# Four-layer graph network with residual layer normalization over sorted edges

A Trainium2 kernel in Tile, and a series of changes to it. Each change is traced through the code, then its result is given.

The kernel puts 200,000 edges, sorted by destination, on 125 partitions and forms segment sums and maxima with VectorE scans, after GpSimd gathers of the source rows. Layer 1 walks 200 blocks of 1000 edges in two halves of 128 channels, which makes `NU` = 400 units; unit u passes through `widen`, `front` and `back`, and `finish` joins the two units of a block. TensorE turns, widens and reduces through PSUM, VectorE runs the softmax scans with a running maximum, ScalarE does `Exp` and `Ln`, and GpSimd does two products per unit. Inside `tc.manual_schedule()` the units overlap in written order, and rotating buffers in the pools `l1i` and `l1w` let a slot be written again once its readers are done. All SBUF pools open at one time share the about 208 KiB of a partition that remain beside the DMA-descriptor scratch.

## The inputs

The reference program's inputs, by name, type and shape:

~~~text
x: float32 [6250, 16]
src: int32 [200000]
dst: int32 [200000]
edge_attr_16: float32 [200000, 16]
edge_weight: float32 [200000]
edge_weight1: float32 [200000, 1]
L1_gnn_W_msg: float32 [16, 256]
L1_gnn_b_msg: float32 [256]
L1_gnn_W_attn: float32 [16, 256]
L1_gnn_b_attn: float32 [256]
L2_gnn_W: float32 [16, 16]
L2_gnn_b: float32 [16]
L3_gnn_eps1: float32 []
L3_gnn_w1a: float32 [16, 16]
L3_gnn_b1a: float32 [16]
L3_gnn_w1b: float32 [16, 16]
L3_gnn_b1b: float32 [16]
L3_gnn_eps2: float32 []
L3_gnn_w2a: float32 [16, 16]
L3_gnn_b2a: float32 [16]
L3_gnn_w2b: float32 [16, 16]
L3_gnn_b2b: float32 [16]
~~~

## The kernel

This version passes the check below.

~~~python
from contextlib import ExitStack
import concourse.bass as bass
import concourse.tile as tile
from concourse import mybir
from concourse.masks import make_identity
from concourse._compat import with_exitstack
F32 = mybir.dt.float32
BF16 = mybir.dt.bfloat16
I32 = mybir.dt.int32
AF = mybir.ActivationFunctionType
OP = mybir.AluOpType
AX = mybir.AxisListType
PSUM = bass.MemoryType.PSUM
DRAM = bass.MemoryType.DRAM
N, E, D = 6250, 200000, 16
P = 125
J = E // P
NJ = N // P
JB = 200
NB = J // JB
K1 = 8
BE = P * K1
NBLK = E // BE
HC = BE // 2
GN = 5
NG = NJ // GN
BIG = 1.0e38
EPS = 1e-5
@with_exitstack
def tile_gnn_resnorm(ctx: ExitStack, tc: tile.TileContext, a: dict, out: bass.AP):
    nc = tc.nc
    consts = ctx.enter_context(tc.tile_pool(name="consts", bufs=1))
    node = ctx.enter_context(tc.tile_pool(name="node", bufs=1))
    dram = ctx.enter_context(tc.tile_pool(name="dram", bufs=1, space=DRAM))
    ident = consts.tile([128, 128], F32, name="ident")
    make_identity(nc, ident)
    eps_t = consts.tile([P, 1], F32, name="eps_t")
    nc.vector.memset(eps_t, EPS)
    src = consts.tile([P, J], I32, name="src")
    nc.sync.dma_start(src, a["src"].rearrange("(p j) -> p j", j=J))
    x_cur = node.tile([P, NJ, D], F32, name="x0")
    nc.sync.dma_start(x_cur, a["x"].rearrange("(p j) f -> p j f", j=NJ))
    def divmod_const(pool, q, r, x, d, w):
        qi = pool.tile([P, w], I32, name="dm_qi")
        t = pool.tile([P, w], F32, name="dm_t")
        qf = pool.tile([P, w], F32, name="dm_q")
        rf = pool.tile([P, w], F32, name="dm_r")
        nc.vector.tensor_scalar(qi, x, 1.0 / d, -(0.5 - 0.5 / d), op0=OP.mult, op1=OP.add)
        nc.vector.tensor_copy(qf, qi)
        nc.vector.scalar_tensor_tensor(rf, qf, -float(d), x, op0=OP.mult, op1=OP.add)
        nc.vector.tensor_scalar(t, rf, 0.0, None, op0=OP.is_lt)
        nc.vector.tensor_sub(qf, qf, t)
        nc.vector.scalar_tensor_tensor(rf, t, float(d), rf, op0=OP.mult, op1=OP.add)
        nc.vector.tensor_scalar(t, rf, float(d), None, op0=OP.is_ge)
        nc.vector.tensor_add(q, qf, t)
        nc.vector.scalar_tensor_tensor(r, t, -float(d), rf, op0=OP.mult, op1=OP.add)
    keep = consts.tile([P, J], F32, name="keep")
    pen = consts.tile([P, J], F32, name="pen")
    pre = consts.tile([P, J], F32, name="pre")
    pen_d = dram.tile([E], F32, name="pen_d")
    pre_d = dram.tile([E, 1], F32, name="pre_d")
    hi = consts.tile([P, J], BF16, name="hi")
    lo = consts.tile([P, J], BF16, name="lo")
    nostart = consts.tile([D + 1, P], F32, name="nostart")
    nostart_pen = consts.tile([D + 1, P], F32, name="nostart_pen")
    idx_end = consts.tile([P, NJ], I32, name="idx_end")
    idx_part = consts.tile([P, NJ], I32, name="idx_part")
    some = consts.tile([P, NJ], F32, name="some")
    none = consts.tile([P, NJ], F32, name="none")
    pre_end = consts.tile([P, NJ, 1], F32, name="pre_end")
    seg = ctx.enter_context(ExitStack())
    sp = seg.enter_context(tc.tile_pool(name="segs", bufs=1))
    pp = seg.enter_context(tc.tile_pool(name="segp", bufs=1, space=PSUM))
    if True:
        dst = sp.tile([P, J + 1], I32, name="dst")
        nc.vector.memset(dst[0:1, 0:1], -1)
        nc.sync.dma_start(dst[0:1, 1:J + 1], a["dst"][0:J].unsqueeze(0))
        nc.sync.dma_start(dst[1:P, :], bass.AP(a["dst"].tensor, a["dst"].offset + J - 1,
                                               [[J, P - 1], [1, J + 1]]))
        nc.vector.tensor_tensor(keep, dst[:, 1:], dst[:, :J], op=OP.is_equal)
        nc.vector.tensor_scalar(pen, keep, -1.0, BIG, op0=OP.add, op1=OP.mult)
        nc.vector.tensor_tensor_scan(pre, keep, keep, 1.0, op0=OP.mult, op1=OP.min)
        nc.sync.dma_start(pen_d.rearrange("(p j) -> p j", j=J), pen)
        nc.sync.dma_start(pre_d.rearrange("(p j) o -> p (j o)", j=J), pre)
        ns = sp.tile([P, D + 1], F32, name="ns")
        nc.vector.tensor_copy(ns, pre[:, J - 1:J].to_broadcast([P, D + 1]))
        ns_ps = pp.tile([D + 1, P], F32, name="ns_ps")
        nc.tensor.transpose(ns_ps, ns, ident[:P, :P])
        nc.vector.tensor_copy(nostart, ns_ps)
        nc.vector.tensor_scalar(nostart_pen, nostart, -1.0, BIG, op0=OP.add, op1=OP.mult)
        W = 400
        for c in range(0, J, W):
            df = sp.tile([P, W], F32, name="df")
            nc.vector.tensor_copy(df, dst[:, 1 + c:1 + c + W])
            divmod_const(sp, hi[:, c:c + W], lo[:, c:c + W], df, NJ, W)
        io = sp.tile([P, P], F32, name="io")
        nc.gpsimd.iota(io, pattern=[[1, P]], base=0, channel_multiplier=0,
                       allow_small_or_imprecise_dtypes=True)
        iob = sp.tile([P, P], BF16, name="iob")
        nc.vector.tensor_copy(iob, io)
        cnt_ps = pp.tile([P, NJ], F32, name="cnt_ps")
        C = 40
        for c in range(0, J, C):
            oh = sp.tile([P, C, P], BF16, name="oh", bufs=2)
            ol = sp.tile([P, C, NJ], BF16, name="ol", bufs=2)
            nc.vector.tensor_tensor(oh, iob.unsqueeze(1).to_broadcast([P, C, P]),
                                    hi[:, c:c + C].unsqueeze(2).to_broadcast([P, C, P]), op=OP.is_equal)
            nc.vector.tensor_tensor(ol, iob[:, :NJ].unsqueeze(1).to_broadcast([P, C, NJ]),
                                    lo[:, c:c + C].unsqueeze(2).to_broadcast([P, C, NJ]), op=OP.is_equal)
            for j in range(C):
                nc.tensor.matmul(cnt_ps, oh[:, j, :], ol[:, j, :], start=(c + j == 0), stop=(c + j == J - 1))
        cnt = sp.tile([P, NJ], F32, name="cnt")
        nc.vector.tensor_copy(cnt, cnt_ps)
        nc.vector.tensor_scalar(some, cnt, 0.0, None, op0=OP.is_gt)
        nc.vector.tensor_scalar(none, cnt, 0.0, None, op0=OP.is_equal)
        run = sp.tile([P, NJ], F32, name="run")
        nc.vector.tensor_tensor_scan(run, cnt, cnt, 0.0, op0=OP.add, op1=OP.bypass)
        upper = sp.tile([P, P], F32, name="upper")
        nc.gpsimd.iota(io, pattern=[[1, P]], base=0, channel_multiplier=-1,
                       allow_small_or_imprecise_dtypes=True)
        nc.vector.tensor_scalar(upper, io, 0.0, None, op0=OP.is_gt)
        off_ps = pp.tile([P, 1], F32, name="off_ps")
        nc.tensor.matmul(off_ps, upper, run[:, NJ - 1:NJ], start=True, stop=True)
        off = sp.tile([P, 1], F32, name="off")
        nc.vector.tensor_copy(off, off_ps)
        end = sp.tile([P, NJ], F32, name="end")
        nc.vector.tensor_scalar(end, run, off, -1.0, op0=OP.add, op1=OP.add)
        nc.vector.tensor_scalar(end, end, 0.0, None, op0=OP.max)
        nc.vector.tensor_copy(idx_end, end)
        pq = sp.tile([P, NJ], F32, name="pq")
        pr = sp.tile([P, NJ], F32, name="pr")
        divmod_const(sp, pq, pr, end, J, NJ)
        nc.vector.tensor_copy(idx_part, pq)
    def gather(dst_ap, table, idx):
        nc.gpsimd.indirect_dma_start(
            out=dst_ap, out_offset=None, in_=table,
            in_offset=bass.IndirectOffsetOnAxis(ap=idx, axis=0))
    def gather_ends(dst_tile, table, idx):
        for j in range(NJ):
            gather(dst_tile[:, j, :], table, idx[:, j:j + 1])
    def layernorm(tmp, dst_ap, y):
        s = tmp.tile([P, NJ], F32, name="ln_s")
        sq = tmp.tile([P, NJ, D], F32, name="ln_sq")
        nc.vector.tensor_reduce(s, y, AX.X, OP.add)
        nc.vector.tensor_scalar(s, s, 1.0 / D, None, op0=OP.mult)
        nc.vector.tensor_sub(y, y, s.unsqueeze(2).to_broadcast([P, NJ, D]))
        nc.vector.tensor_mul(sq, y, y)
        nc.vector.tensor_reduce(s, sq, AX.X, OP.add)
        nc.scalar.activation(s, s, AF.Sqrt, bias=eps_t, scale=1.0 / D)
        nc.vector.reciprocal(s, s)
        nc.vector.tensor_mul(dst_ap, y, s.unsqueeze(2).to_broadcast([P, NJ, D]))
    def edge_scan(tag, table, F, message, is_max):
        rows_d = dram.tile([E, F], F32, name=f"rows_{tag}")
        carry_d = dram.tile([P, F], F32, name=f"carry_{tag}")
        rows_v = rows_d.rearrange("(p j) f -> p j f", j=J)
        with tc.tile_pool(name=f"es_{tag}", bufs=3) as ep, \
                tc.tile_pool(name=f"ec_{tag}", bufs=1) as cp, \
                tc.tile_pool(name=f"eps_{tag}", bufs=1, space=PSUM) as pp:
            prev = None
            for b in range(NB):
                xb = ep.tile([P, JB, F], F32, name="xb")
                for j in range(JB):
                    gather(xb[:, j, :], table, src[:, b * JB + j:b * JB + j + 1])
                message(xb, b)
                sc = ep.tile([P, JB, F], F32, name="sc", bufs=2)
                for f in range(F):
                    if is_max:
                        init = -BIG if prev is None else prev[:, JB - 1, f:f + 1]
                        nc.vector.tensor_tensor_scan(sc[:, :, f], pen[:, b * JB:(b + 1) * JB], xb[:, :, f],
                                                     init, op0=OP.add, op1=OP.max)
                    else:
                        init = 0.0 if prev is None else prev[:, JB - 1, f:f + 1]
                        nc.vector.tensor_tensor_scan(sc[:, :, f], keep[:, b * JB:(b + 1) * JB], xb[:, :, f],
                                                     init, op0=OP.mult, op1=OP.add)
                nc.sync.dma_start(rows_v[:, b * JB:(b + 1) * JB, :], sc)
                prev = sc
            tails_ps = pp.tile([F, P], F32, name="tails_ps")
            tl = cp.tile([P, F], F32, name="tl")
            nc.vector.tensor_copy(tl, prev[:, JB - 1, :])
            nc.tensor.transpose(tails_ps, tl, ident[:P, :P])
            tails = cp.tile([F, P], F32, name="tails")
            nc.vector.tensor_copy(tails, tails_ps)
            car = cp.tile([F, P + 1], F32, name="car")
            nc.vector.memset(car[:, 0:1], -BIG if is_max else 0.0)
            if is_max:
                nc.vector.tensor_tensor_scan(car[:, 1:], nostart_pen[:F], tails, -BIG, op0=OP.add, op1=OP.max)
            else:
                nc.vector.tensor_tensor_scan(car[:, 1:], nostart[:F], tails, 0.0, op0=OP.mult, op1=OP.add)
            car_ps = pp.tile([P, F], F32, name="car_ps")
            nc.tensor.transpose(car_ps, car[:, :P], ident[:F, :F])
            carry = cp.tile([P, F], F32, name="carry")
            nc.vector.tensor_copy(carry, car_ps)
            nc.sync.dma_start(carry_d, carry)
        return rows_d, carry_d
    def at_nodes(tmp, rows_d, carry_d, F, is_max):
        y = tmp.tile([P, NJ, F], F32, name="an_y")
        c = tmp.tile([P, NJ, F], F32, name="an_c")
        gather_ends(y, rows_d, idx_end)
        gather_ends(c, carry_d, idx_part)
        if is_max:
            pe = tmp.tile([P, NJ], F32, name="an_pe")
            nc.vector.tensor_scalar(pe, pre_end.rearrange("p j o -> p (j o)"), -1.0, BIG, op0=OP.add, op1=OP.mult)
            nc.vector.tensor_add(c, c, pe.unsqueeze(2).to_broadcast([P, NJ, F]))
            nc.vector.tensor_max(y, y, c)
        else:
            nc.vector.tensor_mul(c, c, pre_end.to_broadcast([P, NJ, F]))
            nc.vector.tensor_add(y, y, c)
        nc.vector.tensor_mul(y, y, some.unsqueeze(2).to_broadcast([P, NJ, F]))
        return y
    def new_table(t_sb, F, tag):
        t = dram.tile([N, F], F32, name=f"table_{tag}")
        nc.sync.dma_start(t.rearrange("(p j) f -> p j f", j=NJ), t_sb)
        return t
    with tc.tile_pool(name="l0", bufs=1) as lp:
        ew = lp.tile([P, J], F32, name="ew")
        nc.sync.dma_start(ew, a["edge_weight"].rearrange("(p j) -> p j", j=J))
        def tanh_message(xb, b):
            nc.vector.tensor_mul(xb, xb, ew[:, b * JB:(b + 1) * JB].unsqueeze(2).to_broadcast([P, JB, D]))
            nc.scalar.activation(xb, xb, AF.Tanh)
        rows, carry = edge_scan("l0", a["x"], D, tanh_message, False)
        gather_ends(pre_end, pre_d, idx_end)
        y = at_nodes(lp, rows, carry, D, False)
        nc.vector.tensor_add(y, y, x_cur)
        x1 = node.tile([P, NJ, D], F32, name="x1")
        layernorm(lp, x1, y)
        x_cur = x1
    seg.close()
    t1 = new_table(x_cur, D, "x1")
    rows1 = dram.tile([E, D], F32, name="rows_l1")
    with tc.tile_pool(name="l1c", bufs=1) as cp, tc.tile_pool(name="l1i", bufs=3) as ip, \
            tc.tile_pool(name="l1w", bufs=3) as wp, \
            tc.tile_pool(name="l1tr", bufs=2, space=PSUM) as ptr, \
            tc.tile_pool(name="l1mm", bufs=5, space=PSUM) as pmm, \
            tc.tile_pool(name="l1o", bufs=1, space=PSUM) as po:
        src1 = cp.tile([P, NBLK, K1], I32, name="src1")
        nc.sync.dma_start(src1, a["src"].rearrange("(b p k) -> p b k", p=P, k=K1))
        w_m = cp.tile([D, 256], F32, name="w_m")
        w_a = cp.tile([D, 256], F32, name="w_a")
        b_m = cp.tile([128, 2, 1], F32, name="b_m")
        b_a = cp.tile([128, 2, 1], F32, name="b_a")
        nc.sync.dma_start(w_m, a["L1_gnn_W_msg"])
        nc.sync.dma_start(w_a, a["L1_gnn_W_attn"])
        for h in range(2):
            nc.sync.dma_start(b_m[:, h, :], a["L1_gnn_b_msg"][h * 128:(h + 1) * 128].unsqueeze(1))
            nc.sync.dma_start(b_a[:, h, :], a["L1_gnn_b_attn"][h * 128:(h + 1) * 128].unsqueeze(1))
        spread = cp.tile([D, D, D], F32, name="spread")
        nc.vector.tensor_copy(spread, ident[:D, :D].unsqueeze(2).to_broadcast([D, D, D]))
        spread = spread.rearrange("i a o -> i (a o)")
        gath = cp.tile([128, D], F32, name="gath")
        nc.vector.tensor_reduce(gath, ident.rearrange("m (a o) -> m o a", o=D), AX.X, OP.add)
        def load(b):
            e0 = b * BE
            hg = ip.tile([P, K1, D], F32, name="hg", bufs=4)
            for k in range(K1):
                gather(hg[:, k, :], t1, src1[:, b, k:k + 1])
            ef = ip.tile([P, K1, D], F32, name="ef", bufs=4)
            nc.sync.dma_start(ef, a["edge_attr_16"][e0:e0 + BE, :].rearrange("(p k) f -> p k f", k=K1))
            pn = ip.tile([128, BE], F32, name="pn", bufs=4)
            nc.sync.dma_start(pn, pen_d[e0:e0 + BE].partition_broadcast(128))
            return hg, ef, pn
        def turn(hg, ef, pn):
            hT = ip.tile([D, BE], F32, name="hT", bufs=2)
            fT = ip.tile([D, BE], F32, name="fT", bufs=2)
            for g, T in ((hg, hT), (ef, fT)):
                Tv = T.rearrange("f (p k) -> f k p", k=K1)
                for s in range(2):
                    tr = ptr.tile([D, K1 // 2, P], F32, name="tr")
                    for k in range(K1 // 2):
                        nc.tensor.transpose(tr[:, k, :], g[:, s * (K1 // 2) + k, :], ident[:P, :P])
                    nc.scalar.copy(Tv[:, s * (K1 // 2):(s + 1) * (K1 // 2), :], tr)
            return hT, fT, pn
        def widen(h, hT, fT, pn):
            hb = wp.tile([128, BE], F32, name="hb", bufs=2)
            for s in range(2):
                cs = slice(s * HC, (s + 1) * HC)
                hb_ps = pmm.tile([128, HC], F32, name="mm")
                nc.tensor.matmul(hb_ps, spread[:, h * 128:(h + 1) * 128], hT[:, cs], start=True, stop=True)
                nc.scalar.copy(hb[:, cs], hb_ps)
            return hb
        def front(h, hb, hT, fT, pn, before):
            hs = slice(h * 128, (h + 1) * 128)
            e2 = wp.tile([128, BE + 1], F32, name="e2")
            e1 = wp.tile([128, BE], F32, name="e1")
            for s in range(2):
                cs = slice(s * HC, (s + 1) * HC)
                wa_ps = pmm.tile([128, HC], F32, name="mm")
                nc.tensor.matmul(wa_ps, w_a[:, hs], fT[:, cs], start=True, stop=True)
                nc.vector.scalar_tensor_tensor(e2[:, 1 + s * HC:1 + (s + 1) * HC], wa_ps, b_a[:, h, :],
                                               hb[:, cs], op0=OP.add, op1=OP.mult)
                wm_ps = pmm.tile([128, HC], F32, name="mm")
                nc.tensor.matmul(wm_ps, w_m[:, hs], fT[:, cs], start=True, stop=True)
                nc.vector.scalar_tensor_tensor(e1[:, cs], wm_ps, b_m[:, h, :],
                                               hb[:, cs], op0=OP.add, op1=OP.mult)
            U = wp.tile([128, BE], F32, name="U")
            S = wp.tile([128, BE], F32, name="S", bufs=2)
            T = wp.tile([128, BE], F32, name="T", bufs=2)
            if before is None:
                nc.vector.memset(e2[:, 0:1], 0.0)
                init = 0.0
            else:
                nc.vector.tensor_copy(e2[:, 0:1], before[0][:, BE:BE + 1])
                init = before[1][:, BE - 1:BE]
            nc.vector.tensor_tensor_scan(U, e2[:, :BE], pn, init, op0=OP.max, op1=OP.add)
            nc.vector.tensor_sub(S, e2[:, 1:], U)
            nc.vector.tensor_scalar(T, S, 0.0, None, op0=OP.min)
            nc.vector.tensor_scalar(S, S, 0.0, None, op0=OP.max)
            nc.scalar.activation(T, T, AF.Exp)
            nc.scalar.activation(S, S, AF.Exp, scale=-1.0)
            nc.gpsimd.tensor_mul(e1, e1, T)
            return e2, U, S, T, e1
        def back(S, T, e1, before):
            L = wp.tile([128, BE], F32, name="L")
            A = wp.tile([128, BE], F32, name="A")
            R = wp.tile([128, BE], F32, name="R", bufs=6)
            il, ia = (0.0, 0.0) if before is None else (x[:, BE - 1:BE] for x in before)
            nc.vector.tensor_tensor_scan(L, S, T, il, op0=OP.mult, op1=OP.add)
            nc.vector.tensor_tensor_scan(A, S, e1, ia, op0=OP.mult, op1=OP.add)
            nc.scalar.activation(R, L, AF.Ln)
            nc.scalar.activation(R, R, AF.Exp, scale=-1.0)
            nc.gpsimd.tensor_mul(R, R, A)
            return L, A, R
        def finish(b, q):
            o_ps = po.tile([P, K1, D], F32, name="o_ps")
            for k in range(K1):
                for h in range(2):
                    nc.tensor.matmul(o_ps[:, k, :], q[h].rearrange("m (p k) -> m k p", k=K1)[:, k, :], gath,
                                     start=(h == 0), stop=(h == 1))
            o_sb = ip.tile([P, K1, D], F32, name="o_sb")
            nc.scalar.copy(o_sb, o_ps)
            nc.sync.dma_start(rows1[b * BE:(b + 1) * BE, :].rearrange("(p k) f -> p k f", k=K1), o_sb)
        NU = 2 * NBLK
        loaded = {b: load(b) for b in range(2)}
        turned, wide, fronts, backs = {}, {}, {}, {}
        with tc.manual_schedule():
            turned[0] = turn(*loaded.pop(0))
            wide[0] = widen(0, *turned[0])
            nc.scalar.preload_act_table_set("natural_log_exp_and_others")
            for u in range(NU + 3):
                b, h = divmod(u, 2)
                if u < NU:
                    if h == 0 and b + 2 < NBLK:
                        loaded[b + 2] = load(b + 2)
                    if h == 0 and b + 1 < NBLK:
                        turned[b + 1] = turn(*loaded.pop(b + 1))
                    if u + 1 < NU:
                        wide[u + 1] = widen(1 - h, *turned[(u + 1) // 2])
                    before = fronts.pop(u - 2)[:2] if u >= 2 else None
                    fronts[u] = front(h, wide.pop(u), *turned[b], before)
                    if h == 1:
                        turned.pop(b)
                if 1 <= u <= NU:
                    before = backs[u - 3][:2] if u >= 3 else None
                    backs[u - 1] = back(*fronts[u - 1][2:], before)
                if u >= 4 and h == 0:
                    finish(b - 2, (backs.pop(u - 4)[2], backs[u - 3][2]))
                    backs.pop(u - 5, None)
    with tc.tile_pool(name="l1n", bufs=1) as lp:
        y = lp.tile([P, NJ, D], F32, name="y1")
        gather_ends(y, rows1, idx_end)
        nc.vector.tensor_mul(y, y, some.unsqueeze(2).to_broadcast([P, NJ, D]))
        nc.vector.tensor_add(y, y, x_cur)
        x2 = node.tile([P, NJ, D], F32, name="x2")
        layernorm(lp, x2, y)
        x_cur = x2
    t2 = new_table(x_cur, D, "x2")
    G = GN * D
    def block_diagonal(name):
        t = consts.tile([G, G], F32, name=f"bd_{name}")
        nc.vector.memset(t, 0.0)
        for g in range(GN):
            nc.sync.dma_start(t[g * D:(g + 1) * D, g * D:(g + 1) * D], a[name])
        return t
    def row(name):
        t = consts.tile([P, D], F32, name=f"row_{name}")
        nc.sync.dma_start(t, a[name].partition_broadcast(P))
        return t
    def column(name):
        t = consts.tile([G, 1], F32, name=f"col_{name}")
        for g in range(GN):
            nc.sync.dma_start(t[g * D:(g + 1) * D, :], a[name].unsqueeze(1))
        return t
    w2 = block_diagonal("L2_gnn_Wt")
    b2 = row("L2_gnn_b")
    gin_w = []
    for i in (1, 2):
        ep1 = consts.tile([P, 1], F32, name=f"eps_{i}")
        nc.sync.dma_start(ep1, a[f"L3_gnn_eps{i}"].partition_broadcast(P))
        nc.vector.tensor_scalar(ep1, ep1, 1.0, None, op0=OP.add)
        gin_w.append((ep1, block_diagonal(f"L3_gnn_w{i}a"), column(f"L3_gnn_b{i}a"),
                      block_diagonal(f"L3_gnn_w{i}b"), row(f"L3_gnn_b{i}b")))
    def to_columns(tmp, pp, y):
        yT = tmp.tile([G, NG, P], F32, name="yT")
        for g0 in range(0, NG, 4):
            n = min(4, NG - g0)
            tr = pp.tile([G, 4, P], F32, name="ntr")
            for g in range(n):
                nc.tensor.transpose(tr[:, g, :], y[:, (g0 + g) * GN:(g0 + g + 1) * GN, :].rearrange("p j f -> p (j f)"),
                                    ident[:P, :P])
            nc.vector.tensor_copy(yT[:, g0:g0 + n, :], tr[:, :n, :])
        return yT
    def to_nodes(tmp, pp, yT, w, b):
        o = tmp.tile([P, NJ, D], F32, name="tn_o")
        for g0 in range(0, NG, 5):
            ps = pp.tile([P, 5, G], F32, name="tn_ps")
            for g in range(5):
                nc.tensor.matmul(ps[:, g, :], yT[:, g0 + g, :], w, start=True, stop=True)
            nc.vector.tensor_add(o[:, g0 * GN:(g0 + 5) * GN, :], ps.rearrange("p g (j f) -> p (g j) f", f=D),
                                 b.unsqueeze(1).to_broadcast([P, 5 * GN, D]))
        return o
    x3 = node.tile([P, NJ, D + 1], F32, name="x3")
    with tc.tile_pool(name="l2", bufs=1) as lp, tc.tile_pool(name="l2p", bufs=2, space=PSUM) as pp:
        ew1 = lp.tile([P, J], F32, name="ew1")
        nc.sync.dma_start(ew1, a["edge_weight1"].rearrange("(p j) o -> p (j o)", j=J))
        def scaled_message(xb, b):
            nc.vector.tensor_mul(xb, xb, ew1[:, b * JB:(b + 1) * JB].unsqueeze(2).to_broadcast([P, JB, D]))
        rows, carry = edge_scan("l2", t2, D, scaled_message, True)
        y = at_nodes(lp, rows, carry, D, True)
        o = to_nodes(lp, pp, to_columns(lp, pp, y), w2, b2)
        nc.vector.tensor_add(o, o, x_cur)
        layernorm(lp, x3[:, :, :D], o)
        nc.vector.tensor_copy(x3[:, :, D], none)
    t3 = new_table(x3, D + 1, "x3")
    def gin(tag, table, xt, ws, lp, pp):
        ep1, wa, ba, wb, bb = ws
        rows, carry = edge_scan(tag, table, D + 1, lambda xb, b: None, False)
        agg = at_nodes(lp, rows, carry, D + 1, False)
        bad = lp.tile([P, NJ], F32, name="gin_bad")
        nc.vector.tensor_add(bad, agg[:, :, D], xt[:, :, D])
        nc.vector.tensor_scalar(bad, bad, 0.0, None, op0=OP.is_gt)
        z = lp.tile([P, NJ, D], F32, name="gin_z")
        nc.vector.scalar_tensor_tensor(z, xt[:, :, :D], ep1, agg[:, :, :D], op0=OP.mult, op1=OP.add)
        zT = to_columns(lp, pp, z).rearrange("q g p -> q (g p)")
        uT = lp.tile([G, NG, P], F32, name="uT")
        uTf = uT.rearrange("q g p -> q (g p)")
        for c in range(0, NG * P, 500):
            n = min(500, NG * P - c)
            ps = pp.tile([G, 500], F32, name="gin_ps")
            nc.tensor.matmul(ps[:, :n], wa, zT[:, c:c + n], start=True, stop=True)
            nc.scalar.activation(uTf[:, c:c + n], ps[:, :n], AF.Relu, bias=ba)
        return to_nodes(lp, pp, uT, wb, bb), bad
    h3 = node.tile([P, NJ, D + 1], F32, name="h3")
    with tc.tile_pool(name="l3a", bufs=1) as lp, tc.tile_pool(name="l3ap", bufs=2, space=PSUM) as pp:
        o, bad = gin("l3a", t3, x3, gin_w[0], lp, pp)
        nc.vector.tensor_scalar(h3[:, :, :D], o, 0.0, None, op0=OP.max)
        nc.vector.tensor_copy(h3[:, :, D], bad)
    t4 = new_table(h3, D + 1, "h3")
    with tc.tile_pool(name="l3b", bufs=1) as lp, tc.tile_pool(name="l3bp", bufs=2, space=PSUM) as pp:
        o, bad = gin("l3b", t4, h3, gin_w[1], lp, pp)
        m = lp.tile([P, NJ], F32, name="ls_m")
        ex = lp.tile([P, NJ, D], F32, name="ls_ex")
        nc.vector.tensor_reduce(m, o, AX.X, OP.max)
        nc.vector.tensor_sub(o, o, m.unsqueeze(2).to_broadcast([P, NJ, D]))
        nc.scalar.activation(ex, o, AF.Exp)
        nc.vector.tensor_reduce(m, ex, AX.X, OP.add)
        nc.scalar.activation(m, m, AF.Ln)
        nc.vector.tensor_sub(o, o, m.unsqueeze(2).to_broadcast([P, NJ, D]))
        nc.vector.tensor_add(o, o, x3[:, :, :D])
        res = lp.tile([P, NJ, D], F32, name="res")
        layernorm(lp, res, o)
        nc.vector.tensor_scalar(bad, bad, BIG, BIG, op0=OP.mult, op1=OP.mult)
        nc.vector.tensor_sub(bad, bad, bad)
        nc.vector.tensor_add(res, res, bad.unsqueeze(2).to_broadcast([P, NJ, D]))
        nc.sync.dma_start(out.rearrange("(p j) f -> p j f", j=NJ), res)
_INS = ['x', 'src', 'dst', 'edge_attr_16', 'edge_weight', 'edge_weight1',
        'L1_gnn_W_msg', 'L1_gnn_b_msg', 'L1_gnn_W_attn', 'L1_gnn_b_attn', 'L2_gnn_W', 'L2_gnn_b',
        'L3_gnn_eps1', 'L3_gnn_w1a', 'L3_gnn_b1a', 'L3_gnn_w1b', 'L3_gnn_b1b',
        'L3_gnn_eps2', 'L3_gnn_w2a', 'L3_gnn_b2a', 'L3_gnn_w2b', 'L3_gnn_b2b']
def kernel(**inputs):
    import numpy as _np
    import concourse.bacc as _bacc
    from concourse.bass_utils import run_bass_kernel_spmd as _run
    nc = _bacc.Bacc("TRN2", target_bir_lowering=False, num_devices=1)
    arrays, args = {}, {}
    for name in _INS:
        v = _np.asarray(inputs[name])
        if name == 'L2_gnn_W':
            name, v = 'L2_gnn_Wt', v.T
        v = _np.ascontiguousarray(v).reshape(v.shape or (1,))
        arrays[f"in_{name}"] = v
        args[name] = nc.dram_tensor(f"in_{name}", v.shape, mybir.dt.from_np(v.dtype), kind="ExternalInput").ap()
    out = nc.dram_tensor("out_0", (N, D), F32, kind="ExternalOutput").ap()
    with tile.TileContext(nc) as tc:
        tile_gnn_resnorm(tc, args, out)
    r = _run(nc, [arrays], core_ids=[0])
    return r.results[0]["out_0"]
~~~

## The check

Each version is built for the chip and then run in the instruction-level simulator with its race detector on. The run must end, and the outputs must be finite and agree with the reference within bounds. A version can fail by a data race (a PSUM bank conflict among them), a semaphore race, a deadlock, NaN or inf, wrong values, a read of memory that it has not written, or a refusal by the build. The simulator fills memory that was never written with NaN and refuses most reads of bytes that still belong to an earlier tile. Tile gives a tile its slot at its first write; tiles of one tag take their slots in the order in which the code first writes them, while other ready work may be reordered; a deadlock over slots is found when the kernel is built.

## Change 1, to the kernel above

~~~diff
--- before.py
+++ after.py
@@ -292,8 +292,8 @@
                 nc.vector.scalar_tensor_tensor(e1[:, cs], wm_ps, b_m[:, h, :],
                                                hb[:, cs], op0=OP.add, op1=OP.mult)
             U = wp.tile([128, BE], F32, name="U")
-            S = wp.tile([128, BE], F32, name="S", bufs=2)
-            T = wp.tile([128, BE], F32, name="T", bufs=2)
+            S = wp.tile([128, BE], F32, name="S")
+            T = wp.tile([128, BE], F32, name="T")
             if before is None:
                 nc.vector.memset(e2[:, 0:1], 0.0)
                 init = 0.0
~~~

The change drops `bufs=2` from `S` and `T` in `front`, so both take the three buffers of the `l1w` pool. Two things are to be checked: whether every SBUF pool open beside `wp` still fits in a partition with a third `S` and a third `T`, and whether each `S` and `T` slot is rewritten only after `back` and the `e1` multiply have read it.

When `l1w` is entered, `segs` has been closed by `seg.close()`, and `consts`, `node`, `l1c` and `l1i` are open. With each tile padded to 32 bytes per partition and each pool sized for its whole life, `consts` takes 36,608 bytes (`src`, `keep`, `pen` and `pre` 6,400 each, `hi` and `lo` 3,200 each, the rest 4,608). `node` takes 16,448, `l1c` 9,600 and `l1i` 37,632, in all 100,288.

In `l1w` three `e2` buffers are 12,096 bytes. Two `hb`, three each of `e1`, `U`, `S`, `T`, `L` and `A`, and six `R` are 26 buffers of 4,000 bytes. The pool comes to 116,096 and the total to 216,384. The Trainium skill's page "SBUF — State Buffer" leaves 208 KiB, 212,992 bytes, so the sum is at least 3,392 too many.

The order holds: `front(u)` would take the slots of unit u-3, whose `e1` multiply stands in step u-3 and whose `back` stands in step u-2. The pool `l1w` has no place, and the kernel cannot be built.

Verdict: the build refuses it.

Result: the version was refused by the build.

~~~text
ValueError: Not enough space for pool "l1w" with 113.375 kb per partition, max_allocated=0 in MemoryType.SB. There was 109.90625 kb per partition left
  Pool allocated at kernel.py:231
  line 483, in kernel: tile_gnn_resnorm(tc, args, out)
~~~

## Change 2, to the kernel above

~~~diff
--- before.py
+++ after.py
@@ -72,6 +72,8 @@
     sp = seg.enter_context(tc.tile_pool(name="segs", bufs=1))
     pp = seg.enter_context(tc.tile_pool(name="segp", bufs=1, space=PSUM))
     if True:
+        hi = sp.tile([P, J], BF16, name="hi")
+        lo = sp.tile([P, J], BF16, name="lo")
         dst = sp.tile([P, J + 1], I32, name="dst")
         nc.vector.memset(dst[0:1, 0:1], -1)
         nc.sync.dma_start(dst[0:1, 1:J + 1], a["dst"][0:J].unsqueeze(0))
@@ -270,7 +272,7 @@
                     nc.scalar.copy(Tv[:, s * (K1 // 2):(s + 1) * (K1 // 2), :], tr)
             return hT, fT, pn
         def widen(h, hT, fT, pn):
-            hb = wp.tile([128, BE], F32, name="hb", bufs=2)
+            hb = wp.tile([128, BE], F32, name="hb")
             for s in range(2):
                 cs = slice(s * HC, (s + 1) * HC)
                 hb_ps = pmm.tile([128, HC], F32, name="mm")
@@ -292,8 +294,8 @@
                 nc.vector.scalar_tensor_tensor(e1[:, cs], wm_ps, b_m[:, h, :],
                                                hb[:, cs], op0=OP.add, op1=OP.mult)
             U = wp.tile([128, BE], F32, name="U")
-            S = wp.tile([128, BE], F32, name="S", bufs=2)
-            T = wp.tile([128, BE], F32, name="T", bufs=2)
+            S = wp.tile([128, BE], F32, name="S")
+            T = wp.tile([128, BE], F32, name="T")
             if before is None:
                 nc.vector.memset(e2[:, 0:1], 0.0)
                 init = 0.0
@@ -311,7 +313,7 @@
         def back(S, T, e1, before):
             L = wp.tile([128, BE], F32, name="L")
             A = wp.tile([128, BE], F32, name="A")
-            R = wp.tile([128, BE], F32, name="R", bufs=6)
+            R = wp.tile([128, BE], F32, name="R", bufs=4)
             il, ia = (0.0, 0.0) if before is None else (x[:, BE - 1:BE] for x in before)
             nc.vector.tensor_tensor_scan(L, S, T, il, op0=OP.mult, op1=OP.add)
             nc.vector.tensor_tensor_scan(A, S, e1, ia, op0=OP.mult, op1=OP.add)
@@ -332,10 +334,10 @@
         loaded = {b: load(b) for b in range(2)}
         turned, wide, fronts, backs = {}, {}, {}, {}
         with tc.manual_schedule():
+            nc.scalar.preload_act_table_set("natural_log_exp_and_others")
             turned[0] = turn(*loaded.pop(0))
             wide[0] = widen(0, *turned[0])
-            nc.scalar.preload_act_table_set("natural_log_exp_and_others")
-            for u in range(NU + 3):
+            for u in range(NU + 2):
                 b, h = divmod(u, 2)
                 if u < NU:
                     if h == 0 and b + 2 < NBLK:
@@ -351,9 +353,9 @@
                 if 1 <= u <= NU:
                     before = backs[u - 3][:2] if u >= 3 else None
                     backs[u - 1] = back(*fronts[u - 1][2:], before)
-                if u >= 4 and h == 0:
-                    finish(b - 2, (backs.pop(u - 4)[2], backs[u - 3][2]))
-                    backs.pop(u - 5, None)
+                if u >= 3 and h == 1:
+                    finish(b - 1, (backs[u - 3][2], backs[u - 2][2]))
+                    backs.pop(u - 3)
     with tc.tile_pool(name="l1n", bufs=1) as lp:
         y = lp.tile([P, NJ, D], F32, name="y1")
         gather_ends(y, rows1, idx_end)
~~~

The change declares `hi` and `lo` again in `segs`, gives `hb`, `S` and `T` three buffers and `R` four, preloads the activation table earlier, and calls `finish` on odd steps. Two things are to be checked: whether four `R` slots cover every `R` that `finish` has yet to read, and whether the open SBUF pools fit with both declarations of `hi` and `lo` present.

`back(u - 1)` writes `R` of unit u-1 in step u and, with four slots, takes the slot of unit u-5. `finish` stands in odd steps and reads an even unit n in step n+3 and an odd one in step n+2. For n = u-5 these are steps u-2 and u-3, both written before step u, so the wait can be met. `range(NU + 2)` ends at u = 401, where block 199 is finished from units 398 and 399.

`consts`, `node`, `l1c` and `l1i` take 36,608, 16,448, 9,600 and 37,632 bytes, the unused `hi` and `lo` counted. `l1w` has 12,096 for `e2` and 25 buffers of 4,000. The sum is 212,384, under the about 212,800 that a partition offers. The second pair brings `segs` to 51,392; beside `consts`, `node` and the layer 0 pools that makes 185,824.

The preload now precedes the `nc.scalar.copy` calls of `turn` and `widen`. The Trainium skill's page "ScalarE: Activation LUTs" puts copy in every table set, so these copies stay right.

Verdict: it passes the check.

Result: the version passed the check.

## Change 3, on top of change 2

~~~diff
--- before.py
+++ after.py
@@ -72,8 +72,6 @@
     sp = seg.enter_context(tc.tile_pool(name="segs", bufs=1))
     pp = seg.enter_context(tc.tile_pool(name="segp", bufs=1, space=PSUM))
     if True:
-        hi = sp.tile([P, J], BF16, name="hi")
-        lo = sp.tile([P, J], BF16, name="lo")
         dst = sp.tile([P, J + 1], I32, name="dst")
         nc.vector.memset(dst[0:1, 0:1], -1)
         nc.sync.dma_start(dst[0:1, 1:J + 1], a["dst"][0:J].unsqueeze(0))
~~~

The change deletes the `segs` declarations of `hi` and `lo`, so these names refer to the tiles of `consts` again. Two things are to be checked: whether `consts`, holding written `hi` and `lo` to the end, fits in SBUF beside the layer 1 pools, and whether `divmod_const` fills every column of both tiles that the one-hot compares read.

`hi` and `lo` in `consts` are [125, 1600] BF16, 3,200 bytes each, and stay allocated to the end with the rest of that pool's 36,608 bytes. Beside it in layer 1 stand `node` with 16,448, `l1c` with 9,600 and `l1i` with 37,632. `l1w` holds 12,096 bytes of `e2`, 21 buffers of 4,000 for `hb`, `e1`, `U`, `S`, `T`, `L` and `A`, and four for `R`: 112,096. The five pools sum to 212,384, below the about 212,800 bytes that a partition offers. In layer 0, `segs` is down to 44,992 without its pair, so that phase is smaller too.

`for c in range(0, J, W)` runs at c = 0, 400, 800 and 1200 with `W = 400`. Each trip writes `hi[:, c:c + W]` by `nc.vector.tensor_add(q, qf, t)` and `lo[:, c:c + W]` by the last `scalar_tensor_tensor` of `divmod_const`, on all 125 partitions. The compares read 40 slices of 40 columns, 0 to 1599, which are the columns written. The quotients reach 124 and the remainders 49, integers that BF16 holds exactly.

Verdict: it passes the check.

Result: the version passed the check.

## Change 4, on top of change 2

This one passes the check and is taken as given; a later change starts from it.

~~~diff
--- before.py
+++ after.py
@@ -59,8 +59,6 @@
     pre = consts.tile([P, J], F32, name="pre")
     pen_d = dram.tile([E], F32, name="pen_d")
     pre_d = dram.tile([E, 1], F32, name="pre_d")
-    hi = consts.tile([P, J], BF16, name="hi")
-    lo = consts.tile([P, J], BF16, name="lo")
     nostart = consts.tile([D + 1, P], F32, name="nostart")
     nostart_pen = consts.tile([D + 1, P], F32, name="nostart_pen")
     idx_end = consts.tile([P, NJ], I32, name="idx_end")
~~~

## Change 5, to the kernel above

~~~diff
--- before.py
+++ after.py
@@ -270,7 +270,7 @@
                     nc.scalar.copy(Tv[:, s * (K1 // 2):(s + 1) * (K1 // 2), :], tr)
             return hT, fT, pn
         def widen(h, hT, fT, pn):
-            hb = wp.tile([128, BE], F32, name="hb", bufs=2)
+            hb = wp.tile([128, BE], F32, name="hb")
             for s in range(2):
                 cs = slice(s * HC, (s + 1) * HC)
                 hb_ps = pmm.tile([128, HC], F32, name="mm")
@@ -292,8 +292,8 @@
                 nc.vector.scalar_tensor_tensor(e1[:, cs], wm_ps, b_m[:, h, :],
                                                hb[:, cs], op0=OP.add, op1=OP.mult)
             U = wp.tile([128, BE], F32, name="U")
-            S = wp.tile([128, BE], F32, name="S", bufs=2)
-            T = wp.tile([128, BE], F32, name="T", bufs=2)
+            S = wp.tile([128, BE], F32, name="S")
+            T = wp.tile([128, BE], F32, name="T")
             if before is None:
                 nc.vector.memset(e2[:, 0:1], 0.0)
                 init = 0.0
~~~

The change drops `bufs=2` from `hb`, `S` and `T`, so each takes the three buffers of the `l1w` pool. Two things are to be checked: whether three more 1000-column F32 buffers fit in a partition beside `consts`, `node`, `l1c` and `l1i`, and whether each slot of `hb`, `S` and `T` is rewritten only after its last reader in `front` or `back`.

`BE` is 1000, so one buffer of `hb`, `S` or `T` is 4,000 bytes per partition, and each of the three goes from two buffers to three. `l1w` then holds three each of `hb`, `e1`, `U`, `S`, `T`, `L` and `A`, which is 21, and six `R`: 27 buffers, 108,000 bytes. Three `e2` buffers of 1001 columns, padded to 4,032 bytes, add 12,096. The pool needs 120,096.

Open beside it are `consts` with 36,608 bytes (`hi` and `lo` among them), `node` with 16,448, `l1c` with 9,600 and `l1i` with 37,632, together 100,288. That leaves at most 112,704 bytes of the about 208 KiB that a partition offers, and the pool exceeds it by at least 7,392.

Reuse is in order: `widen` in step u takes the `hb` slot of unit u-2, read by `front` in step u-2, and `front(u)` takes the `S` and `T` slots of unit u-3, read by `back` in step u-2. The space for `l1w` is missing, so the build stops there.

Verdict: the build refuses it.

Result: the version was refused by the build.

~~~text
ValueError: Not enough space for pool "l1w" with 117.28125 kb per partition, max_allocated=0 in MemoryType.SB. There was 109.90625 kb per partition left
  Pool allocated at kernel.py:231
  line 483, in kernel: tile_gnn_resnorm(tc, args, out)
~~~

## Change 6, to the kernel above

~~~diff
--- before.py
+++ after.py
@@ -270,7 +270,7 @@
                     nc.scalar.copy(Tv[:, s * (K1 // 2):(s + 1) * (K1 // 2), :], tr)
             return hT, fT, pn
         def widen(h, hT, fT, pn):
-            hb = wp.tile([128, BE], F32, name="hb", bufs=2)
+            hb = wp.tile([128, BE], F32, name="hb")
             for s in range(2):
                 cs = slice(s * HC, (s + 1) * HC)
                 hb_ps = pmm.tile([128, HC], F32, name="mm")
~~~

The change drops `bufs=2` from `hb` in `widen`, so `hb` takes the three buffers of the `l1w` pool. Two things are to be checked: whether one more 1000-column F32 buffer fits in a partition beside every other open SBUF pool, and whether each `hb` slot is refilled by `widen` only after the `front` that reads it has finished both halves.

One `hb` buffer is 1000 F32 columns, 4,000 bytes, and `l1w` now holds three. With 12,096 bytes for `e2`, three each of `hb`, `e1`, `U`, `L` and `A`, two each of `S` and `T`, and six `R`, it has 25 buffers of 4,000 besides `e2`: 112,096 bytes. `consts` takes 36,608, `node` 16,448, `l1c` 9,600 and `l1i` 37,632, together 100,288. The total is 212,384. A partition offers 224 KiB less 16 KiB of DMA-descriptor scratch, about 212,800 bytes, so the declared tiles stay about 400 below it.

In step u `widen` fills `hb` of unit u+1, and with three slots it takes that of unit u-2. The readers of that tile are four `nc.vector.scalar_tensor_tensor` calls in `front(u - 2)`, two for each half `cs`. They stand in step u-2, ahead of the refill by `nc.scalar.copy(hb[:, cs], hb_ps)`, which waits for them. What these reads need, the matmuls of their own step and the copies of step u-3, is written earlier still, so the wait ends.

Verdict: it passes the check.

Result: the version passed the check.

## Change 7, on top of change 3

~~~diff
--- before.py
+++ after.py
@@ -292,8 +292,8 @@
                 nc.vector.scalar_tensor_tensor(e1[:, cs], wm_ps, b_m[:, h, :],
                                                hb[:, cs], op0=OP.add, op1=OP.mult)
             U = wp.tile([128, BE], F32, name="U")
-            S = wp.tile([128, BE], F32, name="S")
-            T = wp.tile([128, BE], F32, name="T")
+            S = wp.tile([128, BE], F32, name="S", bufs=2)
+            T = wp.tile([128, BE], F32, name="T", bufs=2)
             if before is None:
                 nc.vector.memset(e2[:, 0:1], 0.0)
                 init = 0.0
~~~

The change sets `S` and `T` in `front` back to two buffers each, leaving three for `hb` and four for `R`. Two things are to be checked: whether `back` and the `e1` multiply are written ahead of the `front` that reuses their `S` and `T` slots, and whether no engine, running in written order, waits for a slot whose release stands behind it.

With two buffers, `front(u)` takes the `S` and `T` slots of unit u-2. The last readers of those tiles are `nc.gpsimd.tensor_mul(e1, e1, T)` in step u-2 and the `L` and `A` scans of `back`, called as `back(u - 1)` one step after its `front`, so in step u-1. All are written ahead of `nc.vector.tensor_sub(S, e2[:, 1:], U)` of step u. Two tiles of each live at once, units u and u-1, which is the number of slots.

Inside a step the order is `load`, `turn`, `widen`, `front(u)`, `back(u - 1)`, then `finish` in odd steps. `widen` takes the `hb` slot of unit u-2, read in step u-2. `L` and `A` of unit u-1 take the slots of unit u-4, last read as `before` in step u-1. `R` of unit u-1 takes that of unit u-5, read by `finish` in step u-2 or u-3. Each release is written before the write that waits for it, so the earliest unfinished instruction always has what it needs and no circle forms. `l1w` falls to 104,096 bytes and the total to 204,384 of about 212,800.

Verdict: it passes the check.

Result: the version passed the check.

## Change 8, on top of change 4

~~~diff
--- before.py
+++ after.py
@@ -255,12 +255,14 @@
                 gather(hg[:, k, :], t1, src1[:, b, k:k + 1])
             ef = ip.tile([P, K1, D], F32, name="ef", bufs=4)
             nc.sync.dma_start(ef, a["edge_attr_16"][e0:e0 + BE, :].rearrange("(p k) f -> p k f", k=K1))
-            pn = ip.tile([128, BE], F32, name="pn", bufs=4)
-            nc.sync.dma_start(pn, pen_d[e0:e0 + BE].partition_broadcast(128))
-            return hg, ef, pn
-        def turn(hg, ef, pn):
-            hT = ip.tile([D, BE], F32, name="hT", bufs=2)
-            fT = ip.tile([D, BE], F32, name="fT", bufs=2)
+            return hg, ef
+        def load_pen(b):
+            pn = ip.tile([128, BE], F32, name="pn")
+            nc.sync.dma_start(pn, pen_d[b * BE:(b + 1) * BE].partition_broadcast(128))
+            return pn
+        def turn(hg, ef):
+            hT = ip.tile([D, BE], F32, name="hT")
+            fT = ip.tile([D, BE], F32, name="fT")
             for g, T in ((hg, hT), (ef, fT)):
                 Tv = T.rearrange("f (p k) -> f k p", k=K1)
                 for s in range(2):
@@ -268,8 +270,8 @@
                     for k in range(K1 // 2):
                         nc.tensor.transpose(tr[:, k, :], g[:, s * (K1 // 2) + k, :], ident[:P, :P])
                     nc.scalar.copy(Tv[:, s * (K1 // 2):(s + 1) * (K1 // 2), :], tr)
-            return hT, fT, pn
-        def widen(h, hT, fT, pn):
+            return hT, fT
+        def widen(h, hT):
             hb = wp.tile([128, BE], F32, name="hb")
             for s in range(2):
                 cs = slice(s * HC, (s + 1) * HC)
@@ -277,7 +279,7 @@
                 nc.tensor.matmul(hb_ps, spread[:, h * 128:(h + 1) * 128], hT[:, cs], start=True, stop=True)
                 nc.scalar.copy(hb[:, cs], hb_ps)
             return hb
-        def front(h, hb, hT, fT, pn, before):
+        def front(h, hb, fT, pn, before):
             hs = slice(h * 128, (h + 1) * 128)
             e2 = wp.tile([128, BE + 1], F32, name="e2")
             e1 = wp.tile([128, BE], F32, name="e1")
@@ -308,52 +310,60 @@
             nc.scalar.activation(S, S, AF.Exp, scale=-1.0)
             nc.gpsimd.tensor_mul(e1, e1, T)
             return e2, U, S, T, e1
-        def back(S, T, e1, before):
+        def back(S, T, e1, before, other):
             L = wp.tile([128, BE], F32, name="L")
             A = wp.tile([128, BE], F32, name="A")
-            R = wp.tile([128, BE], F32, name="R", bufs=4)
+            R = wp.tile([128, BE], F32, name="R", bufs=5)
             il, ia = (0.0, 0.0) if before is None else (x[:, BE - 1:BE] for x in before)
             nc.vector.tensor_tensor_scan(L, S, T, il, op0=OP.mult, op1=OP.add)
             nc.vector.tensor_tensor_scan(A, S, e1, ia, op0=OP.mult, op1=OP.add)
             nc.scalar.activation(R, L, AF.Ln)
             nc.scalar.activation(R, R, AF.Exp, scale=-1.0)
             nc.gpsimd.tensor_mul(R, R, A)
+            if other is not None:
+                nc.gpsimd.tensor_add(R, R, other)
             return L, A, R
         def finish(b, q):
+            qv = q.rearrange("m (p k) -> m k p", k=K1)
             o_ps = po.tile([P, K1, D], F32, name="o_ps")
             for k in range(K1):
-                for h in range(2):
-                    nc.tensor.matmul(o_ps[:, k, :], q[h].rearrange("m (p k) -> m k p", k=K1)[:, k, :], gath,
-                                     start=(h == 0), stop=(h == 1))
+                nc.tensor.matmul(o_ps[:, k, :], qv[:, k, :], gath, start=True, stop=True)
             o_sb = ip.tile([P, K1, D], F32, name="o_sb")
             nc.scalar.copy(o_sb, o_ps)
             nc.sync.dma_start(rows1[b * BE:(b + 1) * BE, :].rearrange("(p k) f -> p k f", k=K1), o_sb)
         NU = 2 * NBLK
-        loaded = {b: load(b) for b in range(2)}
-        turned, wide, fronts, backs = {}, {}, {}, {}
+        loaded, pens, turned, wide, fronts, backs = {}, {}, {}, {}, {}, {}
         with tc.manual_schedule():
+            for b in range(3):
+                loaded[b] = load(b)
+            for b in range(2):
+                turned[b] = turn(*loaded.pop(b))
+            pens[0] = load_pen(0)
+            wide[0] = widen(0, turned[0][0])
             nc.scalar.preload_act_table_set("natural_log_exp_and_others")
-            turned[0] = turn(*loaded.pop(0))
-            wide[0] = widen(0, *turned[0])
-            for u in range(NU + 2):
+            wide[1] = widen(1, turned[0][0])
+            for u in range(NU + 3):
                 b, h = divmod(u, 2)
+                if u >= 4 and h == 0:
+                    finish(b - 2, backs[u - 3][2])
                 if u < NU:
-                    if h == 0 and b + 2 < NBLK:
-                        loaded[b + 2] = load(b + 2)
+                    if h == 0 and b + 3 < NBLK:
+                        loaded[b + 3] = load(b + 3)
                     if h == 0 and b + 1 < NBLK:
-                        turned[b + 1] = turn(*loaded.pop(b + 1))
-                    if u + 1 < NU:
-                        wide[u + 1] = widen(1 - h, *turned[(u + 1) // 2])
+                        pens[b + 1] = load_pen(b + 1)
+                    if u + 2 < NU:
+                        wide[u + 2] = widen(h, turned[b + 1][0])
+                    if h == 1 and b + 2 < NBLK:
+                        turned[b + 2] = turn(*loaded.pop(b + 2))
                     before = fronts.pop(u - 2)[:2] if u >= 2 else None
-                    fronts[u] = front(h, wide.pop(u), *turned[b], before)
+                    fronts[u] = front(h, wide.pop(u), turned[b][1], pens[b], before)
                     if h == 1:
-                        turned.pop(b)
+                        turned.pop(b), pens.pop(b)
                 if 1 <= u <= NU:
                     before = backs[u - 3][:2] if u >= 3 else None
-                    backs[u - 1] = back(*fronts[u - 1][2:], before)
-                if u >= 3 and h == 1:
-                    finish(b - 1, (backs[u - 3][2], backs[u - 2][2]))
-                    backs.pop(u - 3)
+                    other = backs[u - 2][2] if h == 0 else None
+                    backs[u - 1] = back(*fronts[u - 1][2:], before, other)
+                    backs.pop(u - 4, None)
     with tc.tile_pool(name="l1n", bufs=1) as lp:
         y = lp.tile([P, NJ, D], F32, name="y1")
         gather_ends(y, rows1, idx_end)
~~~

The change loads, turns and widens further ahead, splits out `load_pen`, sums both halves into one `R`, calls `finish` at the head of even steps, and resizes `pn`, `hT`, `fT` and `R`. Two things are to be checked: whether the resized buffers fit in SBUF beside the other open pools, and whether the slots of `hb`, `hT`, `fT`, `pn` and `R` outlast their readers under the new order.

`consts` has no `hi` or `lo` in the version it starts from and takes 30,208 bytes; `node` takes 16,448 and `l1c` 9,600. In `l1i`, `hg` and `ef` are 2,048 each, `o_sb` is 1,536, and `pn`, `hT` and `fT` now have three buffers of 4,000 each, 36,000. That pool is 41,632, and the four together are 97,888.

`l1w` holds 12,096 bytes of `e2`, three each of `hb`, `e1`, `U`, `S`, `T`, `L` and `A`, and five `R`: 26 buffers of 4,000, in all 116,096. The total is 213,984, and a partition offers about 212,800. The pool is about 1,200 bytes too large.

The lifetimes hold. `widen` in step u takes the `hb` slot of unit u-1, read in step u-1. `turn(b + 2)` in step 2b+1 takes the slots of block b-1, last read in step 2b-1, and `pn` of block b+1 takes that of block b-2. `R` of unit n takes that of unit n-5, read in step n-3 or n-2. The space decides, and `l1w` cannot be placed.

Verdict: the build refuses it.

Result: the version was refused by the build.

~~~text
ValueError: Not enough space for pool "l1w" with 113.375 kb per partition, max_allocated=0 in MemoryType.SB. There was 112.25 kb per partition left
  Pool allocated at kernel.py:231
  line 493, in kernel: tile_gnn_resnorm(tc, args, out)
~~~
